# Attention followed by a soft mixture-of-experts feed-forward layer over eight batches

A Trainium2 kernel in raw Bass, and a series of changes to it. Each change is traced through the code, then its result is given.

The kernel runs attention over eight batches of 512 tokens, then builds dispatch and combine weights for eight experts, runs the experts, and mixes their outputs back into the tokens. The sync engine issues the loads and stores. The tensor engine multiplies and transposes into eight PSUM banks, and the scalar, vector and GPSIMD engines round, split, normalise and exponentiate. Most products are taken as three passes over a rounded part and its remainder, listed in `PASSES`. Hand-overs between engines go through named semaphores, whose wait values count such things as loads, batches, experts, halves or token tiles. Constants are loaded once at the start: nine loads share `consts_loaded`, while `ident` and `se` each have a semaphore of their own.

## The inputs

The reference program's inputs, by name, type and shape:

~~~text
L0_attn_x: float32 [8, 512, 256]
L0_attn_w_qkv: float32 [768, 256]
L0_attn_w_out: float32 [256, 256]
L0_attn_b_out: float32 [256]
L0_attn_norm_g: float32 [1, 16, 1, 1]
L0_attn_norm_b: float32 [1, 16, 1, 1]
L0_ffn_norm_gamma: float32 [256]
L0_ffn_slot_norm_gamma: float32 [256]
L0_ffn_slot_embeds: float32 [8, 128, 256]
L0_ffn_w1: float32 [8, 256, 1024]
L0_ffn_b1: float32 [8, 1024]
L0_ffn_w2: float32 [8, 1024, 256]
L0_ffn_b2: float32 [8, 256]
~~~

## The kernel

This version passes the check below. Parts that the changes do not touch are left out, as marked.

~~~python
from contextlib import ExitStack
import concourse.bass as bass
from concourse import mybir
from concourse.bass import ds
F32 = mybir.dt.float32
F32R = mybir.dt.float32r
ALU = mybir.AluOpType
ACT = mybir.ActivationFunctionType
AX = mybir.AxisListType
def attention_then_soft_moe(nc, x, wqkv_t, wout_t, bout, norm_g, norm_b, gamma, slot_gamma,
                            slots_in, w1, b1, w2, b2, identity, head_mask, head_pick, out):
    P = 128
    B, N, D = x.shape
    E, _, HID = w1.shape
    S = slots_in.shape[1]
    NT = N // P
    KD = D // P
    KH = HID // P
    HALVES = 2
    EH = E // HALVES
    BH = B // HALVES
    HALF = BH * S
    DZ = D + 2
    HPT = head_pick.shape[1]
    RING = 4
    XRING = 4
    LN_EPS = 1e-5
    NORM_EPS = 1e-12
    ROOT_D = float(D) ** 0.5
    PASSES = [(0, 0), (0, 1), (1, 0)]
    assert S == P and N == 512 and D == 256 and B == 8 and E == 8 and HALF == 512
    x2_dram = nc.dram_tensor("x2_scratch", [B, N, D], F32, kind="Internal").ap()
    comb_dram = nc.dram_tensor("combine_scratch", [B, E, P, N], F32, kind="Internal").ap()
    def token_tiles(ap):
        return ap.rearrange("b (t p) d -> p (b t) d", p=P)
# ... lines 36 to 39 left out
    with ExitStack() as ctx:
        def sem(name):
            return ctx.enter_context(nc.semaphore(name))
        def sb_in(scope):
            return lambda name, shape, dt=F32: scope.enter_context(nc.sbuf_tensor(name, shape, dt))
        sb = sb_in(ctx)
        slots_eo = sb("slots_eo", [P, E * HALVES, KD * HALF])
        ident = sb("ident", [P, P])
        ones_r = sb("ones_r", [P, P], F32R)
        ones_f = sb("ones_f", [P, P])
# ... lines 50 to 62 left out
        with ExitStack() as scope:
# ... lines 64 to 73 left out
            xin = slots_eo[:, 0:XRING * NT * D // (KD * HALF), :].rearrange("p a (t d) -> p (a t) d", d=D)
            se = slots_eo[:, 8:8 + E * D // (KD * HALF), :].rearrange("p a (t d) -> p (a t) d", d=D)
            se_sq = sb("se_sq", [P, D])
            se_sum = sb("se_sum", [P, E])
# ... lines 78 to 137 left out
        bank = [ctx.enter_context(nc.psum_tensor(f"bank{i}", [P, 512], F32)) for i in range(8)]
        consts_loaded = sem("consts_loaded")
        ident_loaded = sem("ident_loaded")
        se_loaded = sem("se_loaded")
        weights_loaded = sem("weights_loaded")
        x_loaded = sem("x_loaded")
# ... lines 144 to 214 left out
        disp_normed = sem("disp_normed")
        dispT_in_psum = sem("dispT_in_psum")
        disp_hi = sem("disp_hi")
        disp_split = sem("disp_split")
        slots_in_psum = sem("slots_in_psum")
        slots_ready = sem("slots_ready")
        run_min_step = sem("run_min_step")
        min_in_psum = sem("min_in_psum")
        tok_min_ready = sem("tok_min_ready")
        diag_ready = sem("diag_ready")
        shift_in_psum = sem("shift_in_psum")
        comb_shifted = sem("comb_shifted")
        comb_exp = sem("comb_exp")
        w_hi = sem("w_hi")
        w_split = sem("w_split")
        sl_hi = sem("sl_hi")
        sl_split = sem("sl_split")
        h_in_psum = sem("h_in_psum")
        h_act = sem("h_act")
        h_hi = sem("h_hi")
        h_split = sem("h_split")
        eo_steps = sem("eo_steps")
        eo_ready = sem("eo_ready")
        eo_padded = sem("eo_padded")
        eor_hi = sem("eor_hi")
        eor_split = sem("eor_split")
        comb_hi = sem("comb_hi")
        comb_split = sem("comb_split")
        comb_used = sem("comb_used")
        z_inv = sem("z_inv")
        mix_ready = sem("mix_ready")
        m_stats = sem("m_stats")
        m_aggr = sem("m_aggr")
        m_std = sem("m_std")
        m_rstd = sem("m_rstd")
        m_normed = sem("m_normed")
        out_ready = sem("out_ready")
        N_CONSTS = 9
        N_WEIGHTS = 2
        PAIRS = B // 2
        def attention_finished(eng):
            eng.wait_ge(x2_kept, B)
            eng.wait_ge(x2_stored, 16 * B)
            eng.wait_ge(snT_ready, KD * HALVES)
        def weights_finished(eng):
            eng.wait_ge(slots_ready, B * HALVES)
            eng.wait_ge(comb_exp, B * E)
            for r in range(RING):
                eng.wait_ge(comb_stored[r], 16 * B * E // RING)
        def experts_finished(eng):
            eng.wait_ge(eo_steps, E * HALVES * KH)
            eng.wait_ge(eo_ready, E * HALVES)
        def alone(eng):
            eng.nop(nofuse=True)
        block = ctx.enter_context(nc.Block())
        @block.sync
        def _(sp):
            def load_x(b):
                sp.dma_start(xin[:, ds((b % XRING) * NT, NT), :], x_v[:, ds(b * NT, NT), :]).then_inc(x_loaded, 16)
            load_x(0)
            sp.dma_start(ident[:], identity).then_inc(ident_loaded, 16)
            sp.dma_start(wqkvT[:], wqkv_t.rearrange("(k p) o -> p k o", p=P)).then_inc(weights_loaded, 16)
            sp.wait_ge(x_loaded, 16)
            load_x(1)
            sp.dma_start(woutT[:], wout_t.rearrange("(k p) o -> p k o", p=P)).then_inc(weights_loaded, 16)
            sp.dma_start(mask[:], head_mask).then_inc(consts_loaded, 16)
            sp.dma_start(head_sel[:], head_pick).then_inc(consts_loaded, 16)
            sp.dma_start(g_col[:], norm_g).then_inc(consts_loaded, 16)
            sp.dma_start(b_col[:], norm_b).then_inc(consts_loaded, 16)
            sp.dma_start(bout_bc[:], bout.to_broadcast([P, D])).then_inc(consts_loaded, 16)
            sp.dma_start(gam[:], gamma).then_inc(consts_loaded, 16)
            sp.dma_start(sgam[:], slot_gamma).then_inc(consts_loaded, 16)
            sp.dma_start(se, slots_in.rearrange("e s d -> s e d")).then_inc(se_loaded, 16)
            sp.dma_start(b1_sb[:], b1).then_inc(consts_loaded, 16)
            sp.dma_start(b2_bc[:], b2.to_broadcast([P, E, D])).then_inc(consts_loaded, 16)
            def store_x2(b):
                sp.wait_ge(x2_ready, b + 1)
                sp.dma_start(x2_v[:, ds(b * NT, NT), :], proj[:]).then_inc(x2_stored, 16)
            for b in (2, 3):
                sp.wait_ge(x_loaded, 16 * b)
                load_x(b)
            with sp.Fori(4, B) as b:
                sp.wait_ge(x_loaded, 16 * b)
                alone(sp)
                store_x2(b - 4)
                load_x(b)
            with sp.Fori(B - 4, B) as b:
                store_x2(b)
            attention_finished(sp)
            def load_weights(e):
                sp.dma_start(w1_raw, w1_v[:, ds(e * KD, KD), :]).then_inc(w_loaded, 16)
                sp.dma_start(w2_raw, w2_v[:, ds(e * KH, KH), :]).then_inc(w_loaded, 16)
            def load_x2(b):
                sp.dma_start(x2[:], x2_v[:, ds(b * NT, NT), :]).then_inc(x2_loaded, 16)
            def store_combine(b, m):
                sp.wait_ge(comb_exp, b * E + m + 1)
                sp.dma_start(comb_v[:, ds(b * E + m, 1), :], comb[:, m % RING:m % RING + 1, :])\
                    .then_inc(comb_stored[m % RING], 16)
            load_x2(0)
            sp.wait_ge(y_ready, 1)
            load_x2(1)
            load_weights(0)
            with sp.Fori(1, B - 1) as b:
                sp.wait_ge(y_ready, b + 1)
                load_x2(b + 1)
                for m in range(E):
                    store_combine(b - 1, m)
            for b in (B - 2, B - 1):
                for m in range(E):
                    store_combine(b, m)
# ... lines 325 to 329 left out
            def load_combine(b, u):
                sp.dma_start(comb_in[u], comb_v[:, ds(b * E, E), :]).then_inc(comb_loaded[u], 16)
            def load_residual(b, u):
                sp.dma_start(x2_d[:, u], x2_v[:, ds(b * NT, NT), :]).then_inc(x2d_loaded[u], 16)
            def store_out(b, u):
                sp.wait_ge(out_ready, b + 1)
                sp.dma_start(out_v[:, ds(b * NT, NT), :], mix[:, u]).then_inc(out_stored[u], 16)
# ... lines 337 to 341 left out
            with sp.Fori(0, PAIRS - 1) as it:
                for u in range(2):
                    sp.wait_ge(comb_split, (2 * it + u + 1) * E)
                    load_combine(2 * it + u + 2, u)
                    store_out(2 * it + u, u)
                    load_residual(2 * it + u + 2, u)
            for u in range(2):
                store_out(B - 2 + u, u)
            for u in range(2):
                sp.wait_ge(out_stored[u], 16 * PAIRS)
            sp.wait_ge(x2_stored, 16 * B)
            for r in range(RING):
                sp.wait_ge(comb_stored[r], 16 * B * E // RING)
        @block.gpsimd
        def _(pool):
            attention_finished(pool)
            def normalise_dispatch(b, m):
                pool.wait_ge(disp_inv, b * E + m + 1)
                alone(pool)
                nc.gpsimd.tensor_scalar(disp[:, m % RING, :], disp[:, m % RING, :], rz_disp[:, m:m + 1], 1.0,
                                        ALU.mult, ALU.mult).then_inc(disp_normed, 1)
            def rest_of_y(b, first=False):
                pool.wait_ge(y_hi, b + 1)
                if not first:
                    pool.wait_ge(slots_in_psum, b * HALVES)
                alone(pool)
                nc.gpsimd.tensor_tensor(y_r[:, 1], y[:], y_r[:, 0].bitcast(F32), ALU.subtract).then_inc(y_split, 1)
            def weights_of(b, first=False):
                for m in range(E):
                    if m == E - 2:
                        rest_of_y(b, first)
                    normalise_dispatch(b, m)
            weights_of(0, first=True)
            with pool.Fori(1, B) as b:
                weights_of(b)
        @block.tensor
        def _(pe):
            pe.wait_ge(ident_loaded, 16)
            def transpose_xn(b, first):
                pe.wait_ge(xn_ready, b + 1)
                if not first:
                    pe.wait_ge(cw_ready, b)
                for k in range(KD):
                    for t in range(NT):
                        last = pe.transpose(bank[k][:, t * P:(t + 1) * P], xn[:, t, k * P:(k + 1) * P], ident[:])
                last.then_inc(xnT_in_psum, 1)
            def gram_of_x(b, first):
                pe.wait_ge(xn_split, b + 1)
                if not first:
                    pe.wait_ge(heads_ready, b)
                steps = [(t, i, j) for t in range(NT) for i, j in PASSES]
                for m in range(KD):
                    for n, (t, i, j) in enumerate(steps):
                        last = pe.matmul(bank[2][:, m * D:(m + 1) * D], xn_r[:, i, t, m * P:(m + 1) * P],
                                         xn_r[:, j, t, :], start=(n == 0), stop=(n == len(steps) - 1))
                last.then_inc(gram_in_psum, 1)
            def gram_times_kv(b):
                pe.wait_ge(gram_split, b + 1)
                pe.wait_ge(attn_w_split, 1)
                pe.wait_ge(qT_ready, b + 1)
                steps = [(k, i, j) for k in range(KD) for i, j in PASSES]
                for m in range(KD):
                    for n, (k, i, j) in enumerate(steps):
                        last = pe.matmul(bank[m][:, :], gram_r[:, i, k, m * P:(m + 1) * P],
                                         wqkv_r[:, j, k, D:3 * D], start=(n == 0), stop=(n == len(steps) - 1))
                last.then_inc(cw_in_psum, 1)
            def head_products(b):
                pe.wait_ge(cw_ready, b + 1)
                for h in range(KD):
                    for k in range(KD):
                        both = cw[:, k, :].rearrange("p (a c) -> p a c", a=2)[:, :, h * P:(h + 1) * P]
                        pe.matmul(bank[2][:, h * D:(h + 1) * D].rearrange("p (a c) -> p a c", a=2),
                                  wqkvT[:, k, D + h * P:D + (h + 1) * P], both, start=(k == 0), stop=(k == KD - 1))
                for h in range(KD):
                    for k in range(KD):
# ... lines 417 to 455 left out
            def transpose_o(b):
                pe.wait_ge(o_scaled, b + 1)
                for h in range(KD):
                    for t in range(NT):
                        last = pe.transpose(bank[4 + h][:, t * P:(t + 1) * P], o_tok[:, t, h * P:(h + 1) * P], ident[:])
                last.then_inc(oT_in_psum, 1)
            def projection(b):
# ... lines 463 to 470 left out
            def transpose_slots():
                for h in range(HALVES):
                    pe.wait_ge(se_normed, h + 1)
                    for k in range(KD):
                        for e in range(EH):
                            last = pe.transpose(bank[4 + 2 * h + k][:, e * S:(e + 1) * S],
                                                se[:, h * EH + e, k * P:(k + 1) * P], ident[:])
                        last.then_inc(seT_in_psum, 1)
            def attention(b, front=True, back=True, first_back=False):
# ... lines 480 to 498 left out
            transpose_slots()
            pe.wait_ge(consts_loaded, 16 * N_CONSTS)
            attention(1, first_back=True)
            with pe.Fori(2, B) as b:
# ... lines 503 to 505 left out
            def transpose_y(b, first=False):
                pe.wait_ge(y_ready, b + 1)
                if not first:
                    pe.wait_ge(logits_kept, b * E)
                for k in range(KD):
                    for t in range(NT):
                        last = pe.transpose(bank[k][:, t * P:(t + 1) * P], y[:, t, k * P:(k + 1) * P], ident[:])
                last.then_inc(yT_in_psum, 1)
            def logits(b, m):
# ... lines 515 to 523 left out
            def transpose_dispatch(b, m, first=False):
                pe.wait_ge(disp_normed, b * E + m + 1)
                if m >= 2 or not first:
                    pe.wait_ge(disp_split, b * E + m - 1)
                for t in range(NT):
                    last = pe.transpose(bank[2 + m % 2][:, t * S:(t + 1) * S], disp[:, m % RING, t * P:(t + 1) * P],
                                        ident[:])
                last.then_inc(dispT_in_psum, 1)
            slot_steps = [(k, t, i, j) for k in range(KD) for t in range(NT) for i, j in PASSES]
            FILL = len(slot_steps)
# ... lines 534 to 545 left out
            def transpose_min(b):
                pe.wait_ge(run_min_step, (b + 1) * (E - 1))
                for t in range(NT):
                    last = pe.transpose(bank[6][:, t * P:(t + 1) * P], run_min[:, t * P:(t + 1) * P], ident[:])
                last.then_inc(min_in_psum, 1)
            def spread_shift(b, first=False):
                pe.wait_ge(diag_ready, (b + 1) * NT)
                if not first:
                    pe.wait_ge(comb_shifted, b * E)
                pe.matmul(bank[7][:, :], ones_r[:], diag[:].rearrange("p t n -> p (t n)"), start=True, stop=True)\
                    .then_inc(shift_in_psum, 1)
            FILL_AT = [0, 0, 5, 10, 15, 20, FILL]
            QUARTER = FILL // 4
            def weights_of(b, first=False, last=False):
                for m in range(E):
                    logits(b, m)
                    if m >= 2:
                        transpose_dispatch(b, m - 2, first)
                    if not first and 1 <= m <= 5:
                        fill_slots(b - 1, 1, FILL_AT[m], FILL_AT[m + 1])
                fill_slots(b, 0, 0, QUARTER, first)
                if not last:
                    transpose_y(b + 1)
                transpose_min(b)
                fill_slots(b, 0, QUARTER, 2 * QUARTER)
                transpose_dispatch(b, 6, first)
                fill_slots(b, 0, 2 * QUARTER, 3 * QUARTER)
                transpose_dispatch(b, 7, first)
                spread_shift(b, first)
                fill_slots(b, 0, 3 * QUARTER, FILL)
# ... lines 576 to 595 left out
            def expert_out(e, q, i, first=False):
                f, j = divmod(i, KH)
                pe.wait_ge(h_split, e * HALVES * KH + i + 1)
                if j == 0 and not first:
                    pe.wait_ge(eo_ready, (e - 1) * HALVES + f + 1)
                for c in range(BH):
                    for n, (a, w) in enumerate(PASSES):
                        last = pe.matmul(bank[4 + 2 * f + c // 2][:, (c % 2) * D:(c % 2 + 1) * D],
                                         act_r[:, i % RING, a, c * S:(c + 1) * S], w2_r[:, q, w, j, :],
                                         start=(j == 0 and n == 0 and c % 2 == 0), stop=(j == KH - 1 and n == 2),
                                         skip_group_check=True)
                last.then_inc(eo_steps, 1)
            def expert(e, q, first=False):
                for i in range(HALVES * KH):
                    hidden(e, q, i, first)
                    if i >= 2:
                        expert_out(e, q, i - 2, first)
                    elif not first:
                        expert_out(e - 1, 1 - q, HALVES * KH - 2 + i)
# ... lines 615 to 622 left out
            def combine(b, u):
                pe.wait_ge(eor_split, b + 1)
                if not (isinstance(b, int) and b < 2):
                    pe.wait_ge(mix_ready, b - 1)
                for m in range(E):
                    pe.wait_ge(comb_split, b * E + m + 1)
                    for t in range(NT):
                        for n, (i, j) in enumerate(PASSES):
                            last = pe.matmul(bank[4 * u + t][:, 0:DZ], comb_r[:, m % RING, i, t * P:(t + 1) * P],
                                             eo_r[:, u, j, m, :], start=(m == 0 and n == 0),
                                             stop=(m == E - 1 and n == 2))
                    last.then_inc(comb_used, 1)
            pe.wait_ge(eo_padded, 2)
# ... lines 636 to 641 left out
        def _(sc):
            act_fn = nc.scalar.activation
            def norm_slots():
                sc.wait_ge(se_loaded, 16)
                for e in range(E):
                    if e:
                        sc.wait_ge(se_squared, e)
                    act_fn(se_sq[:], se[:, e, :], ACT.Square, bias=zero_col[:], accum_out=se_sum[:, e:e + 1])\
                        .then_inc(se_squared, 1)
                sc.wait_ge(se_squared, E)
                act_fn(se_scale[:], se_sum[:], ACT.Sqrt, bias=zero_col[:]).then_inc(se_rooted, 1)
            def round_slots():
                sc.wait_ge(se_step, 3)
                for h in range(HALVES):
                    for k in range(KD):
                        sc.wait_ge(seT_in_psum, h * KD + k + 1)
                        act_fn(snT[:, 0, k, h * EH * S:(h + 1) * EH * S], bank[4 + 2 * h + k][:, :], ACT.Copy,
                               scale=both_gam[:, k:k + 1]).then_inc(snT_hi, 1)
            def root_x(b):
                sc.wait_ge(x_aggr, b + 1)
                act_fn(rstd[:], mv[:, :, 1], ACT.Sqrt, bias=eps_ln[:]).then_inc(x_std, 1)
            def round_xn(b, first=False):
                sc.wait_ge(xn_ready, b + 1)
                if not first:
                    sc.wait_ge(gram_in_psum, b)
                act_fn(xn_r[:, 0], xn[:], ACT.Copy).then_inc(xn_hi, 1)
# ... lines 668 to 676 left out
            def round_gram(b, first):
                sc.wait_ge(gram_in_psum, b + 1)
                if not first:
                    sc.wait_ge(cw_in_psum, b)
                act_fn(gram_r[:, 0], bank[2][:, :].rearrange("p (k d) -> p k d", k=KD), ACT.Copy)\
                    .then_inc(gram_hi, 1)
            def keep_cw(b, first):
                sc.wait_ge(cw_in_psum, b + 1)
                if not first:
                    sc.wait_ge(heads_in_psum, b)
                for k in range(KD):
                    last = act_fn(cw[:, k, :], bank[k][:, :], ACT.Copy)
                last.then_inc(cw_ready, 1)
# ... lines 690 to 697 left out
            def root_norm(b):
                sc.wait_ge(norm_clamped, b + 1)
                act_fn(nrm[:], nrm[:], ACT.Sqrt, bias=zero_col[:]).then_inc(norm_rooted, 1)
# ... lines 701 to 709 left out
            def root_proj(b):
                sc.wait_ge(p_aggr, b + 1)
                act_fn(rstd2[:], mv2[:, :, 1], ACT.Sqrt, bias=eps_ln[:]).then_inc(p_std, 1)
# ... lines 713 to 748 left out
            def round_yT(b, first=False):
                sc.wait_ge(yT_in_psum, b + 1)
                if not first:
                    sc.wait_ge(logits_in_psum, b * E)
                for k in range(KD):
                    act_fn(yT_r[:, 0, k, :], bank[k][:, :], ACT.Copy).then_inc(yT_hi, 1)
            def round_y(b, first=False):
                sc.wait_ge(y_ready, b + 1)
                if not first:
                    sc.wait_ge(slots_in_psum, b * HALVES)
                act_fn(y_r[:, 0], y[:], ACT.Copy).then_inc(y_hi, 1)
            def exp_dispatch(b, m, first):
                sc.wait_ge(logits_kept, b * E + m + 1)
                if m >= RING or not first:
                    sc.wait_ge(dispT_in_psum, b * E + m - RING + 1)
                act_fn(disp[:, m % RING, :], neg_lt[:, m, :], ACT.Exp, bias=neg_max[:, m:m + 1], scale=-1.0,
                       accum_out=z_disp[:, m:m + 1]).then_inc(disp_exp, 1)
            def round_dispatch(b, m, first):
                sc.wait_ge(dispT_in_psum, b * E + m + 1)
                h = m // EH
                if m % EH == 0 and not first:
                    sc.wait_ge(slots_in_psum, (b - 1) * HALVES + h + 1)
                act_fn(disp_r[:, 0, h, :, (m % EH) * S:(m % EH + 1) * S],
                       bank[2 + m % 2][:, :].rearrange("p (t s) -> p t s", t=NT), ACT.Copy).then_inc(disp_hi, 1)
            def keep_slots(b, h):
                sc.wait_ge(slots_in_psum, b * HALVES + h + 1)
                alone(sc)
                for k in range(KD):
                    dst = slots_eo[:, h * EH * HALVES:(h + 1) * EH * HALVES, :].rearrange(
                        "p (e f) n -> p e (f n)", f=HALVES)
                    at = b * S + b // BH * (KD * HALF - BH * S) + k * HALF
                    last = act_fn(dst[:, :, ds(at, S)],
                                  bank[4 + k][:, :].rearrange("p (e s) -> p e s", e=EH), ACT.Copy,
                                  scale=gam[:, k:k + 1])
                last.then_inc(slots_ready, 1)
            def exp_combine(b, m):
                sc.wait_ge(comb_shifted, b * E + m + 1)
                act_fn(comb[:, m % RING, :], comb[:, m % RING, :], ACT.Exp, bias=zero_col[:], scale=-1.0)\
                    .then_inc(comb_exp, 1)
            def weights_of(b, first=False, last=False):
                if not first:
                    keep_slots(b - 1, 0)
                for m in range(E):
                    exp_dispatch(b, m, first)
                    if m >= 2:
                        round_dispatch(b, m - 2, first)
                    if not first:
                        exp_combine(b - 1, m)
                    if m == 5 and not first:
                        keep_slots(b - 1, 1)
                    if m == 5:
                        round_y(b, first)
                if not last:
                    round_yT(b + 1)
                round_dispatch(b, 6, first)
                round_dispatch(b, 7, first)
            round_yT(0, first=True)
            weights_of(0, first=True)
            with sc.Fori(1, B - 1) as b:
                weights_of(b)
            weights_of(B - 1, last=True)
            keep_slots(B - 1, 0)
            for m in range(E):
                exp_combine(B - 1, m)
            keep_slots(B - 1, 1)
            weights_finished(sc)
            def round_weights(e, q):
                sc.wait_ge(w_loaded, 32 * (e + 1))
                act_fn(w1_r[:, q, 0], w1_raw, ACT.Copy).then_inc(w_hi, 1)
                act_fn(w2_r[:, q, 0], w2_raw, ACT.Copy).then_inc(w_hi, 1)
            def activate(e, i, first):
                n = e * HALVES * KH + i
                sc.wait_ge(h_in_psum, n + 1)
                if i >= 2 or not first:
                    sc.wait_ge(h_split, n - 1)
                alone(sc)
                act_fn(act[:, i % 2, :], bank[i % RING][:, :], ACT.Gelu, bias=b1_sb[:, ds(e * KH + i % KH, 1)])\
                    .then_inc(h_act, 1)
                sc.wait_ge(h_act, n + 1)
                if i >= RING or not first:
                    sc.wait_ge(eo_steps, n - RING + 1)
                act_fn(act_r[:, i % RING, 0, :], act[:, i % 2, :], ACT.Copy).then_inc(h_hi, 1)
            def expert(e, q, first=False, last=False):
                for i in range(HALVES * KH):
                    activate(e, i, first)
                    if i == 6 and not last:
                        if not first:
                            sc.wait_ge(eo_steps, e * HALVES * KH)
                        round_weights(e + 1, 1 - q)
# ... lines 838 to 844 left out
            def round_combine(b, u, m, first=False):
                if m == 0:
                    sc.wait_ge(comb_loaded[u], 16 * (b // 2 + 1))
                if m >= RING or not first:
                    sc.wait_ge(comb_used, b * E + m - RING + 1)
                act_fn(comb_r[:, m % RING, 0, :], comb_in[u][:, m, :], ACT.Copy).then_inc(comb_hi, 1)
            def keep_mix(b, u):
                sc.wait_ge(z_inv, b + 1)
                if not (isinstance(b, int) and b < 2):
                    sc.wait_ge(out_stored[u], 16 * (b // 2))
                for t in range(NT):
                    last = act_fn(mix[:, u, t, :], bank[4 * u + t][:, 0:D], ACT.Copy, scale=rz_d[:, u, t:t + 1])
                last.then_inc(mix_ready, 1)
            def root_mix(b, u):
                sc.wait_ge(m_aggr, b + 1)
                act_fn(rstd_d[:, u, :], mv_d[:, u, :, 1], ACT.Sqrt, bias=eps_ln[:]).then_inc(m_std, 1)
            def combine(b, u, first=False):
                for m in range(E):
                    round_combine(b, u, m, first)
                    if m == 2 and not first:
                        keep_mix(b - 1, 1 - u)
                    if m == 5 and not first:
                        root_mix(b - 1, 1 - u)
            combine(0, 0, first=True)
# ... lines 869 to 877 left out
        def _(dve):
# ... lines 879 to 884 left out
            def scale_slots():
                dve.wait_ge(consts_loaded, 16 * N_CONSTS)
                v.tensor_tensor(both_gam[:], gam[:], sgam[:], ALU.mult).then_inc(se_step, 1)
                dve.wait_ge(se_rooted, 1)
# ... lines 889 to 893 left out
                for h in range(HALVES):
                    for e in range(h * EH, (h + 1) * EH):
                        last = v.tensor_scalar(se[:, e, :], se[:, e, :], se_scale[:, e:e + 1], None, ALU.mult)
                    last.then_inc(se_normed, 1)
            def rest_of_slots():
# ... lines 899 to 905 left out
            def x_rows(b, t, n):
                return xin[:, ds((b % XRING) * NT + t, n), :]
# ... lines 908 to 930 left out
            def rest_of_xnT(b):
                dve.wait_ge(xnT_hi, b + 1)
                for k in range(KD):
                    last = v.tensor_tensor(xnT_r[:, 1, k, :], bank[k][:, :], xnT_r[:, 0, k, :].bitcast(F32),
                                           ALU.subtract)
                last.then_inc(xnT_split, 1)
            def rest_of_gram(b):
                dve.wait_ge(gram_hi, b + 1)
                v.tensor_tensor(gram_r[:, 1], bank[2][:, :].rearrange("p (k d) -> p k d", k=KD),
                                gram_r[:, 0].bitcast(F32), ALU.subtract).then_inc(gram_split, 1)
# ... lines 941 to 950 left out
            def times_q(b):
                dve.wait_ge(gq_in_psum, b + 1)
                for h in range(KD):
                    last = v.tensor_tensor(qGq[:, h, :], bank[4 + h][:, :], qT[:, h, :], ALU.mult)
                last.then_inc(qGq_ready, 1)
            def clamp_norm(b):
                dve.wait_ge(norm_in_psum, b + 1)
                v.tensor_scalar(nrm[:], bank[3][:, 0:NT * KD * HPT], NORM_EPS * NORM_EPS, None, ALU.max)\
                    .then_inc(norm_clamped, 1)
# ... lines 960 to 1033 left out
                    stats_of_x(b + 1)
                if back:
                    rest_of_oT(b - 1)
                if front:
                    keep_heads(b, not back)
                if following:
                    norm_x(b + 1)
            stats_of_x(0)
            norm_x(0, first=True)
            dve.wait_ge(attn_w_hi, 1)
            v.tensor_tensor(wqkv_r[:, 1], wqkvT[:], wqkv_r[:, 0].bitcast(F32), ALU.subtract)
            v.tensor_tensor(wout_r[:, 1], woutT[:], wout_r[:, 0].bitcast(F32), ALU.subtract)\
                .then_inc(attn_w_split, 1)
            dve.wait_ge(consts_loaded, 16 * N_CONSTS)
            attention(0, back=False, end=False)
            scale_slots()
            rest_of_slots()
            attention(1, end=False)
            attention(2, first_end=True)
            with dve.Fori(3, B - 1) as b:
                attention(b)
            attention(B - 1, following=False)
            attention(B, front=False, following=False)
            attention(B + 1, front=False, following=False, back=False)
            attention_finished(dve)
            inv_dev, length = sc_parts[:, 0, :], sc_parts[:, 1, :]
            dve.wait_ge(y_rooted, 1)
            v.reciprocal(inv_dev, roots[:, 0, :]).then_inc(y_step, 1)
            dve.wait_ge(y_step, 1)
            v.scalar_tensor_tensor(out=length, in0=roots[:, 1, :], scalar=ROOT_D, in1=inv_dev,
                                   op0=ALU.mult, op1=ALU.mult).then_inc(y_step, 1)
            dve.wait_ge(y_step, 2)
            v.tensor_scalar(length, length, NORM_EPS, 1.0 / ROOT_D, ALU.max, ALU.mult).then_inc(y_step, 1)
            dve.wait_ge(y_step, 3)
            v.reciprocal(length, length).then_inc(y_step, 1)
            dve.wait_ge(y_step, 4)
            v.tensor_tensor(sc_y[:], length, inv_dev, ALU.mult).then_inc(y_scaled, 1)
            dve.wait_ge(ident_loaded, 16)
            def make_y(b, first=False):
                dve.wait_ge(x2_loaded, 16 * (b + 1))
                dve.wait_ge(y_scaled, 1)
                if not first:
                    dve.wait_ge(y_split, b)
                for t in range(NT):
                    at = b * NT + t
                    last = v.tensor_scalar(y[:, t, :], x2[:, t, :], mv_x2[:, ds(at, 1), 0:1].rearrange(
                        "p a c -> p (a c)"), sc_y[:, ds(at, 1)], ALU.subtract, ALU.mult)
                last.then_inc(y_ready, 1)
            def rest_of_yT(b):
                for k in range(KD):
                    dve.wait_ge(yT_hi, b * KD + k + 1)
                    v.tensor_tensor(yT_r[:, 1, k, :], bank[k][:, :], yT_r[:, 0, k, :].bitcast(F32),
                                    ALU.subtract).then_inc(yT_ready, 1)
            def keep_logits(b, m, first):
                dve.wait_ge(logits_in_psum, b * E + m + 1)
                if not first:
                    dve.wait_ge(disp_exp, (b - 1) * E + m + 1)
                    dve.wait_ge(comb_shifted, (b - 1) * E + m + 1)
                    dve.wait_ge(run_min_step, b * (E - 1))
                v.tensor_scalar(neg_lt[:, m, :], bank[m % 2][:, :], -1.0, None, ALU.mult, ALU.min,
                                accum_out=neg_max[:, m:m + 1]).then_inc(logits_kept, 1)
            def fold_min(b, m, first):
                n = b * (E - 1) + m
                dve.wait_ge(logits_kept, b * E + m + 1)
                if m == 1:
                    if not first:
                        dve.wait_ge(min_in_psum, b)
                    before = neg_lt[:, 0, :]
                else:
                    dve.wait_ge(run_min_step, n - 1)
                    before = run_min[:]
                v.tensor_tensor(run_min[:], before, neg_lt[:, m, :], ALU.min).then_inc(run_min_step, 1)
            def shift_combine(b, m, first=False):
                if m == 0:
                    dve.wait_ge(shift_in_psum, b + 1)
                if m >= RING or not first:
                    dve.wait_ge(comb_stored[m % RING], 16 * (b * (E // RING) + m // RING))
                v.tensor_tensor(comb[:, m % RING, :], neg_lt[:, m, :], bank[7][:, :], ALU.subtract)\
                    .then_inc(comb_shifted, 1)
            def invert_sum(b, m):
                dve.wait_ge(disp_exp, b * E + m + 1)
                v.reciprocal(rz_disp[:, m:m + 1], z_disp[:, m:m + 1]).then_inc(disp_inv, 1)
            def rest_of_dispatch(b, m):
                dve.wait_ge(disp_hi, b * E + m + 1)
                h, cols = m // EH, slice((m % EH) * S, (m % EH + 1) * S)
                v.tensor_tensor(disp_r[:, 1, h, :, cols], bank[2 + m % 2][:, :].rearrange("p (t s) -> p t s", t=NT),
                                disp_r[:, 0, h, :, cols].bitcast(F32), ALU.subtract).then_inc(disp_split, 1)
            def shift_of_tokens(b, first):
# ... lines 1122 to 1127 left out
                for t in range(NT):
                    v.tensor_scalar(diag[:, t, :], ident[:], tok_min[:, t:t + 1], None, ALU.mult)\
                        .then_inc(diag_ready, 1)
            def weights_of(b, first=False, second=False, last=False):
                if not first:
                    shift_combine(b - 1, 0, second)
                for m in range(E):
                    keep_logits(b, m, first)
                    if m:
                        invert_sum(b, m - 1)
                        fold_min(b, m, first)
                    if m + 1 < E and not first:
                        shift_combine(b - 1, m + 1, second)
                    if m >= 3:
                        rest_of_dispatch(b, m - 3)
                    if m == E - 1 and not last:
                        make_y(b + 1)
                invert_sum(b, E - 1)
                rest_of_dispatch(b, 5)
                if not last:
                    rest_of_yT(b + 1)
                shift_of_tokens(b, first)
                rest_of_dispatch(b, 6)
                rest_of_dispatch(b, 7)
# ... lines 1152 to 1161 left out
            def rest_of_weights(e, q):
                for n, (raw, parts) in enumerate(((w1_raw, w1_r), (w2_raw, w2_r))):
                    dve.wait_ge(w_hi, 2 * e + n + 1)
                    v.tensor_tensor(parts[:, q, 1], raw, parts[:, q, 0].bitcast(F32), ALU.subtract)\
                        .then_inc(w_split, 1)
# ... lines 1167 to 1174 left out
            def rest_of_act(e, i):
                n = e * HALVES * KH + i
                dve.wait_ge(h_hi, n + 1)
                v.tensor_tensor(act_r[:, i % RING, 1, :], act[:, i % 2, :], act_r[:, i % RING, 0, :].bitcast(F32),
                                ALU.subtract).then_inc(h_split, 1)
# ... lines 1180 to 1187 left out
            def expert(e, q, first=False, last=False):
                split_slots(e, 1, first)
                for i in range(HALVES * KH):
                    rest_of_act(e, i)
                    if i == 2 and not first:
                        keep_eo(e - 1, 1)
                    if i == KH + 2:
                        keep_eo(e, 0)
                    if i == 7 and not last:
                        rest_of_weights(e + 1, 1 - q)
                    if i == KH + 3 and not last:
                        split_slots(e + 1, 0)
            split_slots(0, 0, first=True)
# ... lines 1201 to 1212 left out
            def split_eo(b, u):
                if not (isinstance(b, int) and b < 2):
                    dve.wait_ge(comb_used, (b - 1) * E)
                src = slots_eo[:].rearrange("p (e f) n -> p e (f n)", f=HALVES)[:, :, ds(b * D, D)]
# ... lines 1217 to 1220 left out
            def rest_of_combine(b, u, m):
                dve.wait_ge(comb_hi, b * E + m + 1)
                v.tensor_tensor(comb_r[:, m % RING, 1, :], comb_in[u][:, m, :], comb_r[:, m % RING, 0, :].bitcast(F32),
                                ALU.subtract).then_inc(comb_split, 1)
            def invert_z(b, u):
                dve.wait_ge(comb_used, (b + 1) * E)
                for t in range(NT):
                    last = v.reciprocal(rz_d[:, u, t:t + 1], bank[4 * u + t][:, D:D + 1])
                last.then_inc(z_inv, 1)
# ... lines 1230 to 1250 left out
            def combine(b, u, first=False, last=False):
                for m in range(E):
                    rest_of_combine(b, u, m)
                    if m == 1 and not first:
                        invert_z(b - 1, 1 - u)
                    if m == 4 and not first:
                        stats_of_mix(b - 1, 1 - u)
                    if m == 5 and not last:
                        split_eo(b + 1, 1 - u)
                    if m == 7 and not first:
                        norm_mix(b - 1, 1 - u)
            split_eo(0, 0)
# ... lines 1263 to 1269 left out
def kernel(L0_attn_x, L0_attn_w_qkv, L0_attn_w_out, L0_attn_b_out, L0_attn_norm_g, L0_attn_norm_b,
# ... lines 1271 to 1275 left out
    P = 128
    x = np.asarray(L0_attn_x)
    D = x.shape[2]
    heads = np.asarray(L0_attn_norm_g).size
    per_head = D // heads
    def by_row(a, rows):
        return np.ascontiguousarray(np.asarray(a).reshape(rows, P).T)
    head_of = np.arange(P) // per_head
    arrays = {
# ... lines 1285 to 1291 left out
        "slot_gamma": by_row(L0_ffn_slot_norm_gamma, D // P),
        "slots_in": np.ascontiguousarray(np.asarray(L0_ffn_slot_embeds)),
        "w1": np.ascontiguousarray(np.asarray(L0_ffn_w1)),
        "b1": by_row(L0_ffn_b1, np.asarray(L0_ffn_b1).size // P),
        "w2": np.ascontiguousarray(np.asarray(L0_ffn_w2)),
        "b2": np.ascontiguousarray(np.asarray(L0_ffn_b2)[None]),
        "identity": np.eye(P, dtype=np.float32),
        "head_pick": (head_of[:, None] == np.arange(P // per_head)[None, :]).astype(np.float32),
        "head_mask": (head_of[:, None] == head_of[None, :]).astype(np.float32),
    }
    nc = bacc.Bacc("TRN2", target_bir_lowering=False, num_devices=1)
    args = {k: nc.dram_tensor(f"in_{k}", a.shape, mybir.dt.from_np(a.dtype), kind="ExternalInput").ap()
            for k, a in arrays.items()}
    out = nc.dram_tensor("out_0", x.shape, F32, kind="ExternalOutput").ap()
# ... lines 1306 to 1309 left out
~~~

## The check

Each version is built for the chip and then run in the instruction-level simulator with its race detector on. The run must end, and the outputs must be finite and agree with the reference within bounds. A version can fail by a data race (a PSUM bank conflict among them), a semaphore race, a deadlock, NaN or inf, wrong values, a read of memory that it has not written, or a refusal by the build. The simulator fills memory that was never written with NaN and refuses most reads of bytes that still belong to an earlier tile.

## Change 1, to the kernel above

~~~diff
--- before.py
+++ after.py
@@ -249,7 +249,7 @@
         m_rstd = sem("m_rstd")
         m_normed = sem("m_normed")
         out_ready = sem("out_ready")
-        N_CONSTS = 9
+        N_CONSTS = 10
         N_WEIGHTS = 2
         PAIRS = B // 2
         def attention_finished(eng):
@@ -786,10 +786,10 @@
                 act_fn(comb[:, m % RING, :], comb[:, m % RING, :], ACT.Exp, bias=zero_col[:], scale=-1.0)\
                     .then_inc(comb_exp, 1)
             def weights_of(b, first=False, last=False):
-                if not first:
-                    keep_slots(b - 1, 0)
                 for m in range(E):
                     exp_dispatch(b, m, first)
+                    if m == 1 and not first:
+                        keep_slots(b - 1, 0)
                     if m >= 2:
                         round_dispatch(b, m - 2, first)
                     if not first:
~~~

The change raises `N_CONSTS` from 9 to 10 and, in the scalar engine's `weights_of`, moves `keep_slots(b - 1, 0)` from before the loop to after `exp_dispatch(b, 1, first)`. Two things are to be checked: whether the loads that increment `consts_loaded` bring it to `16 * N_CONSTS`, and whether the moved `keep_slots` reads `bank[4 + k]` before `fill_slots(b - 1, 1, ...)` overwrites it, with no circular wait.

The loads that carry `.then_inc(consts_loaded, 16)` are those of `mask`, `head_sel`, `g_col`, `b_col`, `bout_bc`, `gam`, `sgam`, `b1_sb` and `b2_bc`. That is nine, each issued once, so the semaphore stops at 9 * 16 = 144; `ident` and `se` raise other semaphores. The vector engine executes `dve.wait_ge(consts_loaded, 16 * N_CONSTS)` ahead of `attention(0, back=False, end=False)`, and this now asks for 160. It parks there for good, 16 short.

The moved `keep_slots(b - 1, 0)` follows `exp_dispatch(b, 1, first)`, which needs `logits_kept` at 8b + 2. The tensor engine issues `logits(b, 0)` and `logits(b, 1)` before its first `fill_slots(b - 1, 1, ...)`, at m = 1, so the move closes no circle.

The move is also never reached. `make_y`, which raises `y_ready`, lies behind the parked wait. Without it `transpose_y(0)` cannot start, `round_yT(0, first=True)` gets no `yT_in_psum`, and the scalar engine does not enter `weights_of`. The engines stop one behind another: a deadlock.

Verdict: it deadlocks.

Result: the version deadlocked.

~~~text
DeadlockException: Deadlock detected!
simulate(): machine quiescent with 10 timeline(s) still parked — deadlock:
  The program has branches, so an instruction said to be still to come may never run.
  Core 0: DVE is stuck at I-4729 (EventSemaphore, just before kernel.py:934): consts_loaded (Sem100) is 144 and must be >= 160. Everything found on this core that adds to it has run; SP I-67 (DMACopy, kernel.py:289) is the last in program order.
  Core 0: PL is stuck at I-368 (EventSemaphore, just before kernel.py:361): x2_kept (Sem168) is 0 and must be >= 8. DVE I-4875 (TensorCopy, kernel.py:1019) would add 1, but comes 104 instructions after I-4729, where DVE is stuck; 4 more instructions would add to it.
[cut]
~~~

## Change 2, to the kernel above

This one passes the check and is taken as given; a later change starts from it.

~~~diff
--- before.py
+++ after.py
@@ -786,10 +786,10 @@
                 act_fn(comb[:, m % RING, :], comb[:, m % RING, :], ACT.Exp, bias=zero_col[:], scale=-1.0)\
                     .then_inc(comb_exp, 1)
             def weights_of(b, first=False, last=False):
-                if not first:
-                    keep_slots(b - 1, 0)
                 for m in range(E):
                     exp_dispatch(b, m, first)
+                    if m == 1 and not first:
+                        keep_slots(b - 1, 0)
                     if m >= 2:
                         round_dispatch(b, m - 2, first)
                     if not first:
@@ -1068,7 +1068,6 @@
             v.reciprocal(length, length).then_inc(y_step, 1)
             dve.wait_ge(y_step, 4)
             v.tensor_tensor(sc_y[:], length, inv_dev, ALU.mult).then_inc(y_scaled, 1)
-            dve.wait_ge(ident_loaded, 16)
             def make_y(b, first=False):
                 dve.wait_ge(x2_loaded, 16 * (b + 1))
                 dve.wait_ge(y_scaled, 1)
~~~

## Change 3, to the kernel above

~~~diff
--- before.py
+++ after.py
@@ -249,7 +249,7 @@
         m_rstd = sem("m_rstd")
         m_normed = sem("m_normed")
         out_ready = sem("out_ready")
-        N_CONSTS = 9
+        N_CONSTS = 10
         N_WEIGHTS = 2
         PAIRS = B // 2
         def attention_finished(eng):
@@ -376,7 +376,7 @@
                 weights_of(b)
         @block.tensor
         def _(pe):
-            pe.wait_ge(ident_loaded, 16)
+            pe.wait_ge(consts_loaded, 16)
             def transpose_xn(b, first):
                 pe.wait_ge(xn_ready, b + 1)
                 if not first:
~~~

The change raises `N_CONSTS` from 9 to 10 and makes the tensor engine's opening wait test `consts_loaded` at 16 instead of `ident_loaded` at 16. Two things are to be checked: whether the tensor engine's opening wait guarantees that `ident` has landed before `transpose_xn` reads it, and whether the loads that increment `consts_loaded` bring it to `16 * N_CONSTS`.

The load of `ident` raises `ident_loaded`, which the tensor engine no longer tests. Its opening wait asks for 16 on `consts_loaded`, to which nine loads, from `mask` to `b2_bc`, add 16 each. The sync engine puts no wait between those nine and none on `ident_loaded` ahead of them. The Trainium skill's page "DMA: Bandwidth & Descriptors" says that completion is not FIFO per issuing engine. The value 16 can therefore come from `mask`, from `b2_bc` or from any other of the nine. The wait names no one load, and it says nothing about `ident`, which `transpose_xn` reads next. This is a semaphore race, and on a chip the transposes could use an identity that is still landing.

The same nine loads reach 144, while `16 * N_CONSTS` is now 160. The vector engine would park in front of `attention(0, back=False, end=False)`, a second fault. The race is met first: the ambiguous wait is the tensor engine's first instruction and is decided as the loads land, whereas a deadlock shows only once every engine has stopped.

Verdict: it fails with a semaphore race.

Result: the version failed with a semaphore race.

~~~text
SemaphoreRace: PE (I-455) waits for semaphore $100 consts_loaded >= 16, which can be met by SP (I-58) (incremented it to 16) and also by SP (I-67) (incremented it to 144): on hardware the wait may pass after either.
~~~

## Change 4, on top of change 2

~~~diff
--- before.py
+++ after.py
@@ -249,7 +249,7 @@
         m_rstd = sem("m_rstd")
         m_normed = sem("m_normed")
         out_ready = sem("out_ready")
-        N_CONSTS = 9
+        N_CONSTS = 10
         N_WEIGHTS = 2
         PAIRS = B // 2
         def attention_finished(eng):
@@ -272,7 +272,7 @@
             def load_x(b):
                 sp.dma_start(xin[:, ds((b % XRING) * NT, NT), :], x_v[:, ds(b * NT, NT), :]).then_inc(x_loaded, 16)
             load_x(0)
-            sp.dma_start(ident[:], identity).then_inc(ident_loaded, 16)
+            sp.dma_start(ident[:], identity).then_inc(consts_loaded, 16)
             sp.dma_start(wqkvT[:], wqkv_t.rearrange("(k p) o -> p k o", p=P)).then_inc(weights_loaded, 16)
             sp.wait_ge(x_loaded, 16)
             load_x(1)
@@ -376,7 +376,7 @@
                 weights_of(b)
         @block.tensor
         def _(pe):
-            pe.wait_ge(ident_loaded, 16)
+            pe.wait_ge(consts_loaded, 16)
             def transpose_xn(b, first):
                 pe.wait_ge(xn_ready, b + 1)
                 if not first:
~~~

The change makes the load of `ident` increment `consts_loaded`, raises `N_CONSTS` from 9 to 10, and makes the tensor engine's opening wait test `consts_loaded` at 16. Two things are to be checked: whether the loads that increment `consts_loaded` total `N_CONSTS`, and whether `consts_loaded` at 16 means that `ident` itself has fully landed when the loads of `mask` and the other constants share that semaphore.

The load of `ident` joins the nine from `mask` to `b2_bc`, so ten loads add 16 each and `consts_loaded` ends at 160. `dve.wait_ge(consts_loaded, 16 * N_CONSTS)` and the tensor engine's wait ahead of `attention(1, first_back=True)` now ask for 160, the full total. When they pass, all ten have landed, so this place holds.

The tensor engine's opening wait asks for 16. The sync engine issues `ident`, then `wqkvT`, waits with `sp.wait_ge(x_loaded, 16)`, and issues `load_x(1)`, `woutT` and `mask`. That wait concerns `load_x(0)`; it does not hold `mask` until `ident` has landed or the tensor engine has passed.

The Trainium skill's page "DMA: Bandwidth & Descriptors" says each participating engine adds 1 as its share lands, and that two transfers in flight on one semaphore fill each other's count. With 128 partitions, `ident` uses 16 engines. Fifteen increments from `ident` and one from `mask` make 16. The wait then passes and `transpose_xn` can read an incomplete `ident`. Since `mask` may supply the count, this is a semaphore race.

Verdict: it fails with a semaphore race.

Result: the version failed with a semaphore race.

~~~text
SemaphoreRace: SP (I-58) increments semaphore 100:consts_loaded from 16 to 32 and is not ordered after PE (I-455)'s wait for it >= 16, which can be met by SP (I-53) (incremented it to 16) and also by this update: on hardware the wait may pass after either.
~~~
